# A change to a kernel

A Trainium2 kernel in raw Bass. Each change is traced through the code before it is run; then its result is given, and at the end why.

## The inputs

The reference program's inputs, by name, type and shape:

~~~text
x: float32 [2, 2048, 512]
ctx_1024: float32 [2, 77, 512]
mask_1x1xSxS2_ik0: int32 [1, 1, 2048, 77]
L0_attn_W_in: float32 [512, 2048]
L0_attn_b_in: float32 [2048]
L0_attn_W_xproj: float32 [1024, 32]
L0_attn_b_xproj: float32 [32]
L0_attn_W_dt: float32 [1024, 1024]
L0_attn_b_dt: float32 [1024]
L0_attn_W_out: float32 [1024, 512]
L0_attn_b_out: float32 [512]
L0_attn_A_log: float32 [1024, 16]
L0_attn_D_param: float32 [1024]
L0_xattn_wq_w: float32 [512, 512]
L0_xattn_wq_b: float32 [512]
L0_xattn_wk_w: float32 [512, 512]
L0_xattn_wk_b: float32 [512]
L0_xattn_wv_w: float32 [512, 512]
L0_xattn_wv_b: float32 [512]
L0_xattn_wo_w: float32 [512, 512]
L0_xattn_wo_b: float32 [512]
L0_ffn_W1: float32 [512, 2048]
L0_ffn_b1: float32 [2048]
L0_ffn_quantum_phases: float32 [2048]
L0_ffn_quantum_weights_real: float32 [2048]
L0_ffn_quantum_weights_imag: float32 [2048]
L0_ffn_W2: float32 [2048, 512]
L0_ffn_b2: float32 [512]
~~~

## The kernel

This version passes the check below. Parts that the changes do not touch are left out, as marked.

~~~python
import math
from contextlib import ExitStack
import concourse.bass as bass
from concourse import mybir
FP32 = mybir.dt.float32
FP16 = mybir.dt.float16
INT32 = mybir.dt.int32
ALU = mybir.AluOpType
ACT = mybir.ActivationFunctionType
AXIS_X = mybir.AxisListType.X
P = 128
BATCH, SEQ, D = 2, 2048, 512
TOKENS = BATCH * SEQ
KD = D // P
INNER, NSTATE = 1024, 16
NJ = INNER // P
CTX = 77
HEADS = 16
DK = D // HEADS
# ... lines 20 to 22 left out
CHUNKS = TOKENS // TC
# ... lines 24 to 26 left out
UNSCALE = 1.0 / W_SCALE
# ... lines 28 to 31 left out
TS = 512
NC = TOKENS // TS
PER_SEQ = SEQ // TS
QUADS = 4
PAIRS = NJ * 8
TOTAL = NC * PAIRS
H_GROUPS = 4
SUMS_BEHIND = 5
OUT_TILES = 16
W_OUT_AT, OUT_AT = 15, 24
def pieces_before(n):
    return n * (NJ * 3 + 1) + (2 if n else 0)
class Plan:
    def __init__(self, n):
        self.n = n
        self.base = max(n - 1, 0) * PAIRS
# ... lines 48 to 61 left out
        at, places = start, {}
        for name in self.order:
            long = name in ("dt4", "dt5", "dt6", "dt7") and 2 <= n < NC - 1 or name == "dt3" and 3 <= n < NC - 1
            count = 2 if name[0] in "uz" else 4 if long else 3
            places[name] = tuple(range(at, at + count))
            at += count
# ... lines 68 to 73 left out
class OutTile:
    def __init__(self, i):
        at = OUT_AT + i // 2 * 5 + i % 2 * 3
        self.pieces = {at + n: ks for n, ks in enumerate(((0, 4), (4, NJ)) if i % 2 else ((0, 3), (3, 6), (6, NJ)))}
        self.first, self.last = at, max(self.pieces)
OUTS = [OutTile(i) for i in range(OUT_TILES)]
def k_range(kn, places, place):
    cuts = {1: (0, kn), 2: (0, kn // 2, kn), 3: (0, 3, 6, kn), 4: (0, 2, 4, 6, kn)}[len(places)]
    i = places.index(place)
    return cuts[i], cuts[i + 1]
PLANS = [Plan(n) for n in range(NC)]
def producing(pair):
    c = pair // PAIRS
    return [(plan, pair - plan.base) for plan in PLANS[c:c + 2]]
def selective_scan_phase(nc, a):
    with ExitStack() as ctx:
        def sb(name, shape, dt=FP32):
            return ctx.enter_context(nc.sbuf_tensor(name, shape, dt))
        def ps(name, shape):
            return ctx.enter_context(nc.psum_tensor(name, shape, FP32))
        def sem(name):
            return ctx.enter_context(nc.semaphore(name))
# ... lines 96 to 100 left out
        w_xp = [sb(f"w_xp_{n}", [P, NJ, 2 * NSTATE], FP16) for n in ("high", "low")]
        b_in = sb("b_in", [P, 2 * NJ])
        b_dt = sb("b_dt", [P, NJ])
        b_xp = sb("b_xp", [2 * NSTATE, 1])
        d_skip = sb("d_skip", [P, NJ])
        decay = sb("decay", [P, NJ * NSTATE])
        carry = sb("carry", [P, NJ * NSTATE])
        zero = sb("zero", [P, 1])
        spread = sb("spread", [P, QUADS, P], FP16)
        gather = sb("gather", [P, QUADS, 32])
        spread_bc = sb("spread_bc", [2 * NSTATE, 2, P])
        x_t = sb("x_t", [P, 2, TS])
        x16 = [sb(f"x_{n}", [P, KD, TS], FP16) for n in ("high", "low")]
        u = sb("u", [P, NJ, TS])
        u16 = [sb(f"u_{n}", [P, NJ, TS], FP16) for n in ("high", "low")]
        zs = sb("zs", [P, 2, TS])
        w_xp32 = zs[:, 0, 0:NJ * 2 * NSTATE].rearrange("p (k n) -> p k n", k=NJ)
        uz = sb("uz", [P, 2, 2, TS])
        soft = sb("soft", [P, 2, TS])
        dt = sb("dt", [P, 2, TS])
        dt16 = sb("dt16", [P, 2, NJ, TS], FP16)
        dtu16 = sb("dtu16", [P, 2, NJ, TS], FP16)
# ... lines 123 to 128 stand in the diff
        y_ps = ps("y_ps", [P, TS])
        pj = ps("pj", [P, TS])
        s_w = [sem(f"a_weights_{n}_loaded") for n in range(6)]
        s_wh, s_wl = sem("a_weights_high"), sem("a_weights_low")
        s_small, s_const, s_decay = sem("a_small_loaded"), sem("a_constants"), sem("a_decay_ready")
        s_x = [sem("a_x_first_half"), sem("a_x_second_half")]
        s_xh, s_xl = sem("a_x_high"), sem("a_x_low")
        s_pj, s_ev = sem("a_projected"), sem("a_evacuated")
        s_us, s_uh, s_ul, s_uout = sem("a_u_silu"), sem("a_u_high"), sem("a_u_low"), sem("a_u_stored")
        s_zs, s_zout = sem("a_z_silu"), sem("a_z_stored")
        s_sexp, s_soft, s_dt, s_dtu = sem("a_soft_exp"), sem("a_soft_ln"), sem("a_dt_ready"), sem("a_dtu_ready")
        s_dhi, s_dlo = sem("a_dt_high"), sem("a_dt_low")
# ... lines 141 to 146 stand in the diff
        s_yout = [sem("a_y_stored_even"), sem("a_y_stored_odd")]
        s_wor, s_woh, s_wol = (sem(f"a_w_out_{n}") for n in ("loaded", "high", "low"))
        s_bcst, s_brep, s_crep = sem("a_bc_stored"), sem("a_b_replicated"), sem("a_c_replicated")
        s_yraw = [sem(f"a_y_tile_loaded_{g}") for g in range(4)]
        s_yh, s_yl, s_op, s_oe = sem("a_y_high"), sem("a_y_low"), sem("a_out_projected"), sem("a_out_evacuated")
        s_first = sem("a_first_rows_loaded")
        s_fb = sem("a_first_bias_added")
        s_ost = [sem("a_out_stored_even"), sem("a_out_stored_odd")]
# ... lines 155 to 158 left out
        stages = (h[:, 0, :, :], h[:, 1, :, :],
                  dt16[:, :, :, :].rearrange("p s j t -> p (s j t)").bitcast(FP32),
                  dtu16[:, :, :, :].rearrange("p s j t -> p (s j t)").bitcast(FP32),
                  h[:, 2, :, :], uz[:, :, :, :].rearrange("p s w t -> p (s w) t"))
        pieces = []
        for n, (name, cols) in enumerate((("w_in", slice(0, 512)), ("w_in", slice(512, 1024)),
                                          ("w_dt", slice(0, 512)), ("w_dt", slice(512, 1024)),
                                          ("w_in", slice(1024, 1536)), ("w_in", slice(1536, 2048)))):
            w, kn = (w_in, KD) if name == "w_in" else (w_dt, NJ)
            where = (slice(None), slice(None), cols)
# ... lines 169 to 178 stand in the diff
            def next_x(n, part):
                sp.wait_ge(s_xl, 2 * n + part)
                load_x(n, part, x_t)
            def store_u(n, part):
                sp.wait_ge(s_uh, 2 * n + part + 1)
                sp.dma_start(a["u_t"].rearrange("(j p) t -> p j t", p=P)[:, 4 * part:4 * part + 4, n * TS:(n + 1) * TS],
                             u[:, 4 * part:4 * part + 4, :]).then_inc(s_uout, 16)
            def store_z(n, pair):
                sp.wait_ge(s_zs, 4 * n + pair + 1)
                sp.dma_start(a["z_t"].rearrange("(j p) t -> p j t", p=P)[:, 2 * pair:2 * pair + 2, n * TS:(n + 1) * TS],
                             zs[:, :, :]).then_inc(s_zout, 16)
            def load_u(c, j):
# ... lines 191 to 194 left out
                sp.dma_start(uz[:, n % 2, 0, :], a["u_t"][j * P:(j + 1) * P, c * TS:(c + 1) * TS]).then_inc(s_ux[n % 2], 16)
            def load_z(c, j):
# ... lines 197 to 200 left out
                sp.dma_start(uz[:, n % 2, 1, :], a["z_t"][j * P:(j + 1) * P, c * TS:(c + 1) * TS]).then_inc(s_zx[n % 2], 16)
            def store_y(n):
                c, j = n // NJ, n % NJ
                sp.wait_ge(s_y, n + 1)
                sp.dma_start(a["y_t"][j * P:(j + 1) * P, c * TS:(c + 1) * TS], uz[:, n % 2, 1, :]).then_inc(s_yout[n % 2], 16)
            def replicate_bc(n):
# ... lines 207 to 209 left out
                if n >= 2:
                    sp.wait_ge(s_m1, (n - 1) * PAIRS)
                    sp.wait_ge(s_hc, (n - 1) * PAIRS)
                for w, (dst, done) in enumerate(((b_rep, s_brep), (c_rep, s_crep))):
                    for r in range(P // NSTATE):
                        sp.dma_start(dst[r * NSTATE:(r + 1) * NSTATE, n % 2, :], a["bc"][n, w * NSTATE:(w + 1) * NSTATE, :])\
                            .then_inc(done, 16)
# ... lines 217 to 223 left out
            sp.dma_start(decay[:, :], a["a_log"]).then_inc(s_small, 16)
# ... lines 225 to 243 left out
                store_y(1)
                load_u(0, 3)
                load_z(0, 3)
                store_z(0, 3)
                next_x(1, 1)
                store_y(2)
            def step(c, j):
# ... lines 251 to 256 stand in the diff
                    next_x(c + 1, 0)
                if j == 1:
                    store_z(c, 2)
                if j == 2:
                    store_z(c, 3)
                if more or j == 0:
                    store_y(c * NJ + j - 1)
                if more:
                    if j == 6:
                        replicate_bc(c + 1)
                    if j == 2:
                        next_x(c + 1, 1)
                    if j == 4:
                        store_u(c + 1, 0)
                    if j == 5:
# ... lines 272 to 277 stand in the diff
                    sp.wait_ge(s_wol, i + 1)
                else:
                    sp.wait_ge(s_yl, 2 * (i - 3))
                for r in range(2):
                    sp.dma_start(w_out_raw[:, 2 * g + r, :].rearrange("p (q t) -> p q t", q=4),
                                 a["y_t"].rearrange("(j p) t -> p j t", p=P)[:, 4 * r:4 * r + 4, i * P:(i + 1) * P])\
                        .then_inc(s_yraw[g], 16)
            def store_out_tile(i):
                sp.wait_ge(s_oe, i + 1)
                sp.dma_start(a["o"][i * P:(i + 1) * P, :], zs[:, i % 2, :]).then_inc(s_ost[i % 2], 16)
            def last_chunk(s):
                if s == OUT_AT - 2:
                    sp.wait_ge(s_pj, pieces_before(NC))
                    sp.wait_ge(s_dtu, NC * NJ)
                    sp.wait_ge(s_uout, 16 * 2 * NC)
# ... lines 293 to 296 left out
                    sp.wait_ge(s_xl, 2 * NC)
# ... lines 298 to 310 left out
            for c in range(NC):
                for j in range(4 if c == 0 else 0, NJ):
                    step(c, j)
                    if c == NC - 2 and j == 6:
                        sp.wait_ge(s_pj, PLANS[NC - 1].index("u7") + 1)
                        sp.dma_start(w_out_raw, a["w_out"].rearrange("(k p) n -> p k n", p=P)).then_inc(s_wor, 16)
                    if c == NC - 1:
# ... lines 318 to 323 left out
            store_y(NC * NJ - 1)
            for q in range(2):
                sp.wait_ge(s_yout[q], 16 * NC * NJ // 2)
        @block.tensor
        def _(pe):
            def rep_dt(pair):
                c, j, p = place(pair)
                n = c * NJ + j
# ... lines 332 to 344 stand in the diff
                    pe.wait_ge(s_dlo, c * NJ + j + 1)
                if pair >= 1:
                    pe.wait_ge(s_m1, pair)
                for s in range(2):
                    for o in range(2):
                        i = 2 * (p % 2) + o
                        last = nc.tensor.matmul(u_ps[:, o, :], spread[32 * i:32 * i + 32, p // 2, :],
                                                dtu16[32 * i:32 * i + 32, s, j, :], start=(s == 0), stop=(s == 1))
                last.then_inc(s_du, 1)
            def sums(g):
                c, j, q = g // 32, g % 32 // 4, g % 4
                if g < TOTAL // 2 - 1:
# ... lines 357 to 364 left out
                for i in range(4):
                    last = nc.tensor.matmul(y_ps[32 * i:32 * i + 32, :], gather[:, q, :], h[:, g % H_GROUPS, i, :],
# ... lines 367 to 374 left out
            def project(plan, name, w, col, x, k0, k1, kn, dst, width=P, free=None):
# ... lines 376 to 378 left out
                for k in range(k0, k1):
                    last = split_product(nc, dst, [part[:, k, col:col + width] for part in w],
# ... lines 381 to 386 left out
            def produce(plan, s):
# ... lines 388 to 402 left out
                if s in plan.bc:
                    pe.wait_ge(s_ul, 2 * n + 1 + min(plan.bc.index(s), 1))
                    project(plan, "bc", w_xp, 0, u16, *k_range(NJ, plan.bc, s), NJ, pj[0:2 * NSTATE, :], 2 * NSTATE)
            def keep_awake():
                pe.wait_ge(s_ev, pieces_before(NC))
                for k in range(6):
                    nc.tensor.matmul(pj[:, :], w_out[0][:, 0, 0:P], w_out[0][:, 0, :], start=True, stop=True)
            def out_piece(i, s):
                out = OUTS[i]
                k0, k1 = out.pieces[s]
                if s == out.first:
                    if i == 0:
                        pe.wait_ge(s_ev, pieces_before(NC))
# ... lines 416 to 421 left out
                for k in range(k0, k1):
                    tokens = slice(k % 4 * P, k % 4 * P + P)
# ... lines 424 to 434 left out
            for t in range(NJ):
                if t % 4 == 0:
                    pe.wait_ge(s_wl, 1 + t // 4)
                dst = r_ps[:, t, :] if t < 4 else u_ps[:, t - 4, :] if t < 6 else y_ps[:, :] if t == 6 else pj[:, :]
# ... lines 439 to 442 left out
            dt0_ps, bc_ps = r_ps[:, 0, :], r_ps[0:2 * NSTATE, 1, :]
            half = NJ // 2
            pe.wait_ge(s_ul, 1)
            pe.wait_ge(s_wl, 4)
            project(first, "dt0", w_dt, 0, u16, 0, half, NJ, dt0_ps, free=1)
            project(first, "bc", w_xp, 0, u16, 0, half, NJ, bc_ps, 2 * NSTATE, free=2)
            pe.wait_ge(s_ul, 2)
            project(first, "dt0", w_dt, 0, u16, half, NJ, NJ, dt0_ps)
            project(first, "bc", w_xp, 0, u16, half, NJ, NJ, bc_ps, 2 * NSTATE)
            project(first, "dt1", w_dt, P, u16, 0, half, NJ, pj[:, :], free=NJ)
# ... lines 453 to 461 stand in the diff
                if pair + 2 < TOTAL:
                    rep_dtu(pair + 2)
                for plan, s in producing(pair):
                    produce(plan, s)
                s = pair - (NC - 1) * PAIRS
                if PLANS[-1].dt[-1][-1] - PAIRS < s < OUT_AT:
                    if s == PLANS[-1].dt[-1][-1] - PAIRS + 1:
# ... lines 469 to 475 left out
                if pair + 2 < TOTAL:
                    rep_dt(pair + 2)
            sums(TOTAL // 2 - 2)
            sums(TOTAL // 2 - 1)
        @block.scalar
        def _(act):
# ... lines 482 to 488 left out
            def weights_high(n):
                act.wait_ge(s_w[n], 16)
                nc.scalar.activation(pieces[n][2], pieces[n][0], ACT.Copy, scale=W_SCALE).then_inc(s_wh, 1)
            def evacuate_u(plan, t):
# ... lines 493 to 497 left out
                nc.scalar.activation(u[:, t, :], pj[:, :], ACT.Identity, bias=b_in[:, t:t + 1], scale=UNSCALE)\
                    .then_inc(s_ev, 1)
            def silu_u(plan, t):
                tiles = slice(t - 1, t + 1)
# ... lines 502 to 504 left out
            def u_high(n, part):
                tiles = slice(4 * part, 4 * part + 4)
# ... lines 507 to 512 left out
            def evacuate_z(plan, t):
# ... lines 514 to 517 left out
                nc.scalar.activation(zs[:, t % 2, :], pj[:, :], ACT.Identity, bias=b_in[:, NJ + t:NJ + t + 1],
                                     scale=UNSCALE).then_inc(s_ev, 1)
# ... lines 520 to 523 left out
            def evacuate_bc(plan, src):
                act.wait_ge(s_pj, plan.index("bc") + 1)
                if plan.n >= 2:
                    act.wait_ge(s_bcst, 16 * (plan.n - 1))
                nc.scalar.activation(bc[:, :], src, ACT.Identity, bias=b_xp[:, 0:1], scale=UNSCALE).then_inc(s_ev, 1)
            def evacuate_b(plan, src):
                act.wait_ge(s_pj, plan.index("B") + 1)
                nc.scalar.activation(b_rep[:, 0, :], src, ACT.Copy).then_inc(s_ev, 1)
            def evacuate_c(plan, src):
                act.wait_ge(s_pj, plan.index("C") + 1)
# ... lines 534 to 539 stand in the diff
                nc.scalar.activation(dt[:, g % 2, :], src, ACT.Relu, bias=b_dt[:, t:t + 1], scale=UNSCALE)
                nc.scalar.activation(soft[:, g % 2, :], src, ACT.Abs, bias=b_dt[:, t:t + 1], scale=UNSCALE)\
                    .then_inc(s_ev, 1)
            def softplus(plan, t):
                g = plan.n * NJ + t
                act.wait_ge(s_ev, plan.index(f"dt{t}") + 1)
                nc.scalar.activation(soft[:, g % 2, :], soft[:, g % 2, :], ACT.Exp, scale=-1.0).then_inc(s_sexp, 1)
                act.wait_ge(s_sexp, g + 1)
                nc.scalar.activation(soft[:, g % 2, :], soft[:, g % 2, :], ACT.Ln, bias=1.0).then_inc(s_soft, 1)
            def dt_high(plan, t):
# ... lines 550 to 552 left out
                    act.wait_ge(s_wl, 6)
                if n:
                    act.wait_ge(s_rep, (n - 1) * PAIRS + 8 * t + 8)
                    act.wait_ge(s_du, (n - 1) * PAIRS + 8 * t + 8)
                nc.scalar.activation(dt16[:, 0, t, :], dt[:, g % 2, :], ACT.Copy)
                nc.scalar.activation(dtu16[:, 0, t, :], soft[:, g % 2, :], ACT.Copy).then_inc(s_dhi, 1)
            def exps(pair):
                c, j, p = place(pair)
# ... lines 561 to 571 stand in the diff
            def skip(n):
                act.wait_ge(s_ux[n % 2], 16 * (n // 2 + 1))
                nc.scalar.activation(uz[:, n % 2, 0, :], uz[:, n % 2, 0, :], ACT.Copy,
                                     scale=d_skip[:, n % NJ:n % NJ + 1]).then_inc(s_skip, 1)
            def before_exps(plan, s):
                for t in range(NJ):
                    if plan.n and s == plan.u[t][-1]:
                        evacuate_u(plan, t)
# ... lines 580 to 583 left out
                if plan.bc and s == plan.bc[-1]:
                    evacuate_bc(plan, pj[0:2 * NSTATE, :])
# ... lines 586 to 601 left out
            def w_out_high(q):
                if q == 0:
                    act.wait_ge(s_wor, 16)
                    act.wait_ge(s_pj, PLANS[NC - 1].index("z7") + 1)
                rows = slice(2 * q, 2 * q + 2)
                nc.scalar.activation(w_out[0][:, rows, :], w_out_raw[:, rows, :], ACT.Copy, scale=W_SCALE).then_inc(s_woh, 1)
            def y_high(i):
                g = i % 4
                if i == 0:
                    act.wait_ge(s_pj, pieces_before(NC))
# ... lines 612 to 615 left out
            def evacuate_out(i):
                act.wait_ge(s_op, i + 1)
                if i == 2:
                    act.wait_ge(s_zout, 16 * 4 * NC)
                if i >= 4:
                    act.wait_ge(s_ost[i % 2], 16 * (i // 2 - 1))
                nc.scalar.activation(zs[:, i % 2, :], pj[:, :], ACT.Copy, scale=UNSCALE).then_inc(s_oe, 1)
            first = PLANS[0]
            def evacuate_first_u(t):
                act.wait_ge(s_pj, t + 1)
                src = r_ps[:, t, :] if t < 4 else u_ps[:, t - 4, :] if t < 6 else y_ps[:, :] if t == 6 else pj[:, :]
                nc.scalar.activation(u[:, t, :], src, ACT.Silu, bias=b_in[:, t:t + 1], scale=UNSCALE).then_inc(s_ev, 1)
# ... lines 628 to 632 left out
            nc.scalar.activation(w_xp[0][:, :, :], w_xp32[:, :, :], ACT.Copy, scale=W_SCALE).then_inc(s_wh, 1)
            nc.scalar.activation(decay[:, :], decay[:, :], ACT.Exp).then_inc(s_decay, 1)
# ... lines 635 to 645 left out
            evacuate_dt(first, 0, r_ps[:, 0, :])
            softplus(first, 0)
            evacuate_bc(first, r_ps[0:2 * NSTATE, 1, :])
            dt_high(first, 0)
            evacuate_b(first, r_ps[:, 2, :])
            evacuate_c(first, r_ps[:, 3, :])
            act.wait_ge(s_decay, 2)
            exps(0)
            exps(1)
            weights_high(5)
            for pair in range(TOTAL):
                for plan, s in producing(pair):
                    before_exps(plan, s)
                s = pair - (NC - 1) * PAIRS
                for i in range(2, OUT_TILES):
                    if s == OUTS[i].last:
# ... lines 662 to 668 stand in the diff
                    after_exps(plan, q)
                if W_OUT_AT <= s < W_OUT_AT + 4:
                    w_out_high(s - W_OUT_AT)
                for i in range(OUT_TILES):
                    if s == OUTS[i].first - 2:
                        y_high(i)
        @block.vector
        def _(dve):
            def weights_low(high, stage, low, n):
                dve.wait_ge(s_wh, n + 1)
                nc.vector.scalar_tensor_tensor(low, stage, W_SCALE, high, ALU.mult, ALU.subtract).then_inc(s_wl, 1)
            def dbu(pair):
                c, j, p = place(pair)
# ... lines 682 to 685 left out
                elif pair % PAIRS == 0:
                    dve.wait_ge(s_brep, 16 * (P // NSTATE) * c)
                if g >= H_GROUPS:
                    dve.wait_ge(s_sum, g - H_GROUPS + 1)
                o = 2 * (pair % 2)
                nc.vector.tensor_tensor(h[:, g % H_GROUPS, o:o + 2, :], u_ps[:, :, :],
                                        b_rep[:, c % 2:c % 2 + 1, :].broadcast_to([P, 2, TS]), ALU.mult).then_inc(s_m1, 1)
            def scans(pair):
                c, j, p = place(pair)
# ... lines 695 to 707 stand in the diff
                nc.vector.tensor_tensor(uz[:, n % 2, 1, :], y_ps[:, :], uz[:, n % 2, 1, :], ALU.mult).then_inc(s_y, 1)
            def w_out_low(q):
                dve.wait_ge(s_woh, q + 1)
                rows = slice(2 * q, 2 * q + 2)
                nc.vector.scalar_tensor_tensor(w_out[1][:, rows, :], w_out_raw[:, rows, :], W_SCALE, w_out[0][:, rows, :],
                                               ALU.mult, ALU.subtract).then_inc(s_wol, 1)
            def x0_tile(i):
                dve.wait_ge(s_op, i + 1)
                if i == 0:
                    dve.wait_ge(s_first, 32)
                nc.vector.scalar_tensor_tensor(a["x0"][:, i, :], pj[:, :], UNSCALE, a["x0"][:, i, :], ALU.mult, ALU.add)\
# ... lines 719 to 725 left out
            nc.vector.tensor_scalar(decay[:, :], decay[:, :], -1.0, None, ALU.mult).then_inc(s_decay, 1)
# ... lines 727 to 733 left out
            nc.vector.tensor_tensor(dt[:, 0, :], dt[:, 0, :], soft[:, 0, :], ALU.add).then_inc(s_dt, 1)
            dve.wait_ge(s_dt, 1)
            nc.vector.tensor_tensor(soft[:, 0, :], dt[:, 0, :], u[:, 0, :], ALU.mult).then_inc(s_dtu, 1)
            dve.wait_ge(s_dhi, 1)
            nc.vector.tensor_tensor(dt16[:, 1, 0, :], dt[:, 0, :], dt16[:, 0, 0, :], ALU.subtract)
# ... lines 739 to 741 left out
            for pair in range(TOTAL):
                if pair + 1 < TOTAL:
# ... lines 744 to 747 left out
                s = pair - (NC - 1) * PAIRS
# ... lines 749 to 758 left out
            dve.wait_ge(s_carry, TOTAL)
            rows = h[:, (TOTAL - 1) // 2 % H_GROUPS, 2:4, :]
            nc.vector.tensor_tensor(rows, rows, c_rep[:, (NC - 1) % 2:(NC - 1) % 2 + 1, :].broadcast_to([P, 2, TS]), ALU.mult)\
                .then_inc(s_hl, 1)
            gate(NC * NJ - 1)
        @block.gpsimd
        def _(pool):
            def x_low(n, part):
                pool.wait_ge(s_xh, 2 * n + part + 1)
                ks = slice(2 * part, 2 * part + 2)
                nc.gpsimd.tensor_tensor(x16[1][:, ks, :], x_t[:, :, :], x16[0][:, ks, :], ALU.subtract).then_inc(s_xl, 1)
            def u_low(n, part, t0, t1):
                pool.wait_ge(s_uh, 2 * n + part + 1)
                tiles = slice(4 * part + t0, 4 * part + t1)
# ... lines 773 to 775 left out
            def dt_and_dtu(plan, t):
                g = plan.n * NJ + t
                pool.wait_ge(s_soft, g + 1)
                nc.gpsimd.tensor_tensor(dt[:, g % 2, :], dt[:, g % 2, :], soft[:, g % 2, :], ALU.add).then_inc(s_dt, 1)
                pool.wait_ge(s_dt, g + 1)
                pool.wait_ge(s_uh, 2 * plan.n + t // 4 + 1)
                nc.gpsimd.tensor_tensor(soft[:, g % 2, :], dt[:, g % 2, :], u[:, t, :], ALU.mult).then_inc(s_dtu, 1)
            def dt_low(plan, t):
                g = plan.n * NJ + t
                pool.wait_ge(s_dhi, g + 1)
                nc.gpsimd.tensor_tensor(dt16[:, 1, t, :], dt[:, g % 2, :], dt16[:, 0, t, :], ALU.subtract)
                nc.gpsimd.tensor_tensor(dtu16[:, 1, t, :], soft[:, g % 2, :], dtu16[:, 0, t, :], ALU.subtract)\
                    .then_inc(s_dlo, 1)
            def weigh(pair):
                c, j, p = place(pair)
                pool.wait_ge(s_carry, pair + 1)
                if pair == 0:
                    pool.wait_ge(s_ev, PLANS[0].index("C") + 1)
                elif pair % PAIRS == 0:
                    pool.wait_ge(s_crep, 16 * (P // NSTATE) * c)
                o = 2 * (pair % 2)
# ... lines 797 to 802 stand in the diff
                    if n and s == plan.x[part] + 1:
                        x_low(n, part)
                    if n and s == plan.u_high[part] + 1:
                        u_low(n, part, 0, 2)
                    if n and s == plan.u_high[part] + 2:
                        u_low(n, part, 2, 4)
                for t in range(NJ):
                    if n == 0 and t == 0:
# ... lines 811 to 821 left out
            nc.gpsimd.memset(zero[:, :], 0.0).then_inc(s_const, 1)
            nc.gpsimd.memset(spread[:, :, :], 0.0).then_inc(s_const, 1)
            x_low(0, 0)
            for i in range(4):
                pool.wait_ge(s_const, 2 + i)
                nc.gpsimd.affine_select(out=spread[:, :, :], in_=spread[:, :, :], compare_op=ALU.not_equal, fill=1.0,
                                        base=-32 * i, pattern=[[-8, QUADS], [-1, 8], [0, NSTATE]], channel_multiplier=1)\
# ... lines 829 to 831 left out
            nc.gpsimd.affine_select(out=spread_bc[:, :, :], in_=spread_bc[:, :, :], compare_op=ALU.not_equal, fill=1.0,
                                    base=0, pattern=[[-NSTATE, 2], [0, 8], [-1, NSTATE]], channel_multiplier=1)\
# ... lines 834 to 837 left out
            nc.gpsimd.affine_select(out=gather[:, :, :], in_=gather[:, :, :], compare_op=ALU.is_ge, fill=0.0,
                                    base=0, pattern=[[P, QUADS], [-NSTATE, 32]], channel_multiplier=1).then_inc(s_const, 1)
            pool.wait_ge(s_const, 10)
            nc.gpsimd.affine_select(out=gather[:, :, :], in_=gather[:, :, :], compare_op=ALU.is_ge, fill=0.0,
                                    base=NSTATE - 1, pattern=[[-P, QUADS], [NSTATE, 32]], channel_multiplier=-1)\
                .then_inc(s_const, 1)
            nc.gpsimd.memset(a["ident"][:, :], 0.0).then_inc(a["s_ident"], 1)
            pool.wait_ge(a["s_ident"], 1)
            nc.gpsimd.affine_select(out=a["ident"][:, :], in_=a["ident"][:, :], compare_op=ALU.not_equal, fill=1.0,
                                    base=0, pattern=[[-1, P]], channel_multiplier=1).then_inc(a["s_ident"], 1)
            pool.wait_ge(s_dt, 1)
            pool.wait_ge(s_dtu, 1)
            pool.wait_ge(s_dlo, 1)
# ... lines 851 to 856 stand in the diff
                for i in range(OUT_TILES):
                    for r in range(2):
                        if s == OUTS[i].first - 2 + r:
                            y_low(i, r)
                if s == OUT_AT:
                    pool.wait_ge(s_pj, pieces_before(NC))
                    nc.gpsimd.memset(a["kv_inputs"][-1], 1.0).then_inc(a["s_ones"], 1)
                if s == OUT_AT - 2:
                    pool.wait_ge(s_xl, 2 * NC)
# ... lines 866 to 873 left out
TWO_PI = 2.0 * math.pi
# ... lines 875 to 877 left out
def attention_ffn_phase(nc, a):
    with ExitStack() as ctx:
        def sb(name, shape, dt=FP32):
            return ctx.enter_context(nc.sbuf_tensor(name, shape, dt))
        def ps(name, shape):
            return ctx.enter_context(nc.psum_tensor(name, shape, FP32))
        def sem(name):
            return ctx.enter_context(nc.semaphore(name))
        ident = a["ident"]
        w_out = sb("w_out", [P, 2, NJ, D], FP16)
        w_q = sb("w_q", [P, 2, KD, D], FP16)
        w_o = sb("w_o", [P, 2, KD, D], FP16)
# ... lines 890 to 892 left out
        rows = sb("rows", [P, 3, D])
# ... lines 894 to 903 left out
        y16 = sb("y16", [P, 2, NJ, TC], FP16)
# ... lines 905 to 908 left out
        xa16 = sb("xa16", [P, 2, KD, TC], FP16)
        q_t = sb("q_t", [P, KD, TC])
        x2_16 = sb("x2_16", [P, 2, KD, TC], FP16)
# ... lines 912 to 922 left out
        act16 = sb("act16", [P, 2, NF, TC], FP16)
# ... lines 924 to 998 left out
        def _(sp):
# ... lines 1000 to 1012 left out
            def store_projection(i, src):
                sp.wait_ge(s_oe, i + 1)
                load(a["o"].rearrange("(t p) d -> p t d", p=P)[:, EARLY_OUT * NT + i:EARLY_OUT * NT + i + 1, :],
                     src.unsqueeze(1), s_ost)
# ... lines 1017 to 1023 left out
            def first():
# ... lines 1025 to 1030 left out
                for n, name in enumerate(("b_out", "b_o", "b_2")):
                    load(rows[:, n, :], a[name].broadcast_to([P, D]), s_rows)
# ... lines 1033 to 1083 left out
        def _(pe):
            mm = nc.tensor.matmul
            def transposes(src, dst, done):
# ... lines 1087 to 1089 left out
                last.then_inc(done, 1)
# ... lines 1091 to 1135 left out
            def values(batch, ks, bias):
# ... lines 1137 to 1139 left out
                if bias:
# ... lines 1141 to 1161 left out
            def scores(c, t, batch, lanes, ops):
# ... lines 1163 to 1170 left out
                for i in range(HU):
                    for lane in lanes:
                        rows_of = slice(lane * DK, (lane + 1) * DK)
# ... lines 1174 to 1298 left out
        def _(act):
            def weights_high(n):
# ... lines 1301 to 1309 left out
                nc.scalar.activation(pieces[n][2], pieces[n][0], ACT.Copy, scale=W_SCALE).then_inc(s_whi, 1)
            def deviation(n, i, count):
                act.wait_ge(s_mv[n], count)
                nc.scalar.activation(std[:, i, :], mv[:, i, :, 1], ACT.Sqrt, bias=eps[:, 0:1]).then_inc(s_sd[n], 1)
# ... lines 1314 to 1323 left out
            def queries_out(c, tiles):
                for t in tiles:
# ... lines 1326 to 1329 left out
                    nc.scalar.activation(q_t[:, t, :], sps_by_k[:, t, :], ACT.Identity, bias=b_q[:, t:t + 1],
                                         scale=UNSCALE * DK ** -0.5).then_inc(s_q, 1)
# ... lines 1332 to 1338 left out
            def out_evacuated(i, psum):
# ... lines 1340 to 1342 left out
                nc.scalar.activation(o_out[:, :] if i < OPS_FIRST * NT else out_ring[i % NT], psum[:, i % NT, :], ACT.Copy,
                                     scale=UNSCALE).then_inc(s_oe, 1)
            def ring_stored(m):
                act.wait_ge(s_ost, (m + 1) * NT * 16)
            def keys_out():
                act.wait_ge(s_kvp, 1)
                for t in range(KD):
                    last = nc.scalar.activation(k_t[:, :, t, :], keys_psum(t).rearrange("p (b n) -> p b n", b=BATCH),
                                                ACT.Identity, bias=a["b_k"][:, t:t + 1])
# ... lines 1352 to 1356 left out
            def hid_out(b, n):
                act.wait_ge(s_actl, b * NU + max(n - 2, 0))
                act.wait_ge(s_hp, b * NF + 2 * n + 2)
                for i in range(2):
                    f = 2 * n + i
                    nc.scalar.activation(arg[:, n % 3, i, :], fps[:, n % 2, i, :], ACT.Identity,
                                         bias=turns[:, f:f + 1], scale=UNSCALE * 0.1 / TWO_PI)
                for i in range(2):
                    f = 2 * n + i
                    last = nc.scalar.activation(hid[:, n % 3, i, :], fps[:, n % 2, i, :], ACT.Identity,
                                                bias=b_1[:, f:f + 1], scale=UNSCALE)
                last.then_inc(s_h, 1)
            def sine(b, n):
                act.wait_ge(s_fr, b * NU + n + 1)
                nc.scalar.activation(arg[:, n % 3, :, :], arg[:, n % 3, :, :], ACT.Sin, scale=6.283185).then_inc(s_sin, 1)
# ... lines 1372 to 1376 left out
            def exps(c, t):
                act.wait_ge(s_sma, c * NT * 2 + 2 * t + 2)
                nc.scalar.activation(pr[:, t, :, :], pr[:, t, :, :], ACT.Exp).then_inc(s_pexp, 1)
# ... lines 1380 to 1386 left out
            def values_high(c, t):
# ... lines 1388 to 1390 left out
                tokens = slice(t * P, (t + 1) * P)
                nc.scalar.activation(xa16[:, 0, :, tokens], tr_of_tile[:, t, :, :], ACT.Copy).then_inc(s_av, 1)
            def first():
# ... lines 1394 to 1422 left out
                nc.scalar.activation(tmp[:, 0:2, :], tmp[:, 0:2, :], ACT.Sin, scale=6.283185).then_inc(s_par, 1)
# ... lines 1424 to 1518 left out
        def _(dve):
# ... lines 1520 to 1524 left out
            def weights_low(n):
# ... lines 1526 to 1529 left out
                nc.vector.scalar_tensor_tensor(pieces[n][3], pieces[n][0], W_SCALE, pieces[n][2], ALU.mult, ALU.subtract)\
                    .then_inc(s_wlo, 1)
            def low_of(src, dst, high_done, count, done):
                dve.wait_ge(high_done, count)
                nc.vector.tensor_tensor(dst[:, 1, :, :], src, dst[:, 0, :, :], ALU.subtract).then_inc(done, 1)
            def residual_wo(c, par, t):
# ... lines 1536 to 1540 left out
                nc.vector.scalar_tensor_tensor(x2[:, par, t, :], sps[:, t, :], UNSCALE, x1[:, par, t, :], ALU.mult, ALU.add)\
                    .then_inc(s_rwo, 1)
            def residual_w2(d, par):
                dve.wait_ge(s_xb2, d + 1)
                for t in range(NT):
                    dve.wait_ge(s_w2, d * NT + t + 1)
                    nc.vector.scalar_tensor_tensor(x2[:, par, t, :], nat[:, t, :], UNSCALE, x2[:, par, t, :], ALU.mult, ALU.add)\
# ... lines 1548 to 1560 left out
            def normalize(n, i, c, x, into=None):
# ... lines 1562 to 1564 left out
                for t in range(NT):
                    nc.vector.tensor_scalar((x if into is None else into)[:, t, :], x[:, t, :], mv[:, i, t, 0:1], rstd[:, i, t:t + 1],
                                            ALU.subtract, ALU.mult).then_inc(s_x[n], 1)
            def fraction(b, n):
                dve.wait_ge(s_h, b * NU + n + 1)
                nc.vector.tensor_scalar(whole[:, n % 2, :, :], arg[:, n % 3, :, :], ROUND, ROUND, ALU.add, ALU.subtract)\
# ... lines 1571 to 1574 left out
            def mix(b, n):
                dve.wait_ge(s_sin, b * NU + n + 1)
                for i in range(2):
                    f = 2 * n + i
                    nc.vector.scalar_tensor_tensor(hid[:, n % 3, i, :], arg[:, n % 3, i, :], gain[:, f:f + 1],
                                                   hid[:, n % 3, i, :], ALU.mult, ALU.add).then_inc(s_mix, 1)
# ... lines 1581 to 1584 left out
            def mask(c):
                dve.wait_ge(s_mask, (c + 1) * 16)
                nc.vector.tensor_scalar(cap[:, :, :], mask_i[:, :, :], 0.0, KEPT, ALU.not_equal, ALU.mult).then_inc(s_cap, 1)
                dve.wait_ge(s_cap, c * 2 + 1)
                nc.vector.tensor_scalar(cap[:, :, :], cap[:, :, :], MASKED, None, ALU.add).then_inc(s_cap, 1)
            def masked(c, t, lanes):
                for lane in lanes:
# ... lines 1592 to 1595 left out
                    nc.vector.tensor_tensor(pr[:, t, HU * lane:HU * (lane + 1), :],
                                            sps[:, unit % 2, 0:HU * CTX].rearrange("p (h k) -> p h k", k=CTX),
                                            cap[:, t:t + 1, :].broadcast_to([P, HU, CTX]), ALU.min).then_inc(s_sc, 1)
# ... lines 1599 to 1601 left out
            def less_maximum(c, t):
                dve.wait_ge(s_sma, c * NT * 2 + 2 * t + 1)
                nc.vector.tensor_tensor(pr[:, t, :, :], pr[:, t, :, :],
                                        smax[:, t, :].unsqueeze(2).broadcast_to([P, HEADS, CTX]), ALU.subtract)\
                    .then_inc(s_sma, 1)
            def exp_sums(c, t):
                dve.wait_ge(s_pexp, c * NT + t + 1)
                nc.vector.tensor_reduce(ssum[:, t, :], pr[:, t, :, :], AXIS_X, ALU.add).then_inc(s_ss, 1)
            def probabilities(c, t):
# ... lines 1611 to 1613 left out
                nc.vector.tensor_tensor(pr[:, t, :, :], pr[:, t, :, :],
                                        sinv[:, t, :].unsqueeze(2).broadcast_to([P, HEADS, CTX]), ALU.mult).then_inc(s_pn, 1)
            def values_low(c, t):
                dve.wait_ge(s_av, c * NT + t + 1)
                tokens = slice(t * P, (t + 1) * P)
                nc.vector.tensor_tensor(xa16[:, 1, :, tokens], tr_of_tile[:, t, :, :], xa16[:, 0, :, tokens], ALU.subtract)\
                    .then_inc(s_avl, 1)
            def first():
# ... lines 1622 to 1627 left out
                nc.vector.tensor_scalar(b_q[:, :], b_q[:, :], DK ** -0.5, None, ALU.mult).then_inc(s_bq, 1)
# ... lines 1629 to 1644 left out
                link(nc.vector.tensor_scalar(tmp[:, 2, :], theta[:, :], 1.0 / TWO_PI, ROUND, ALU.mult, ALU.add))
                link(nc.vector.tensor_scalar(tmp[:, 2, :], tmp[:, 2, :], ROUND, None, ALU.subtract))
                link(nc.vector.scalar_tensor_tensor(theta[:, :], tmp[:, 2, :], -6.28125, theta[:, :], ALU.mult, ALU.add))
                link(nc.vector.scalar_tensor_tensor(theta[:, :], tmp[:, 2, :], -(TWO_PI - 6.28125), theta[:, :], ALU.mult, ALU.add))
                link(nc.vector.tensor_scalar(turns[:, :], theta[:, :], 1.0 / TWO_PI, None, ALU.mult))
                link(nc.vector.tensor_scalar(tmp[:, 0, :], turns[:, :], 0.25, None, ALU.add))
                link(nc.vector.tensor_copy(tmp[:, 1, :], turns[:, :]))
                for i in range(2):
                    link(nc.vector.tensor_scalar(tmp[:, 2, :], tmp[:, i, :], ROUND, ROUND, ALU.add, ALU.subtract))
# ... lines 1654 to 1657 left out
                link(nc.vector.scalar_tensor_tensor(turns[:, :], b_1[:, :], 0.1 / TWO_PI, turns[:, :], ALU.mult, ALU.add))
# ... lines 1659 to 1664 left out
                link(nc.vector.tensor_tensor(tmp[:, 0, :], tmp[:, 0, :], w_re[:, :], ALU.mult))
                link(nc.vector.tensor_tensor(tmp[:, 1, :], tmp[:, 1, :], w_im[:, :], ALU.mult))
                link(nc.vector.tensor_tensor(tmp[:, 0, :], tmp[:, 0, :], tmp[:, 1, :], ALU.add))
                link(nc.vector.tensor_scalar(tmp[:, 0, :], tmp[:, 0, :], 0.1, None, ALU.mult))
                nc.vector.tensor_tensor(gain[:, :], tmp[:, 0, :], w_im[:, :], ALU.mult).then_inc(s_parv, 1)
# ... lines 1670 to 1778 left out
        def _(pool):
            def row(n):
                return rows[:, n:n + 1, :].broadcast_to([P, NT, D])
            def o_bias(c):
                pool.wait_ge(s_oin, c * 16)
                nc.gpsimd.tensor_tensor(o_in[:, :, :], o_in[:, :, :], row(0), ALU.add).then_inc(s_ob, 1)
            def x1_sum(c, par):
                pool.wait_ge(s_ob, c)
                pool.wait_ge(s_xin, c * 16)
                nc.gpsimd.tensor_tensor(x1[:, par, :, :], x1[:, par, :, :], o_in[:, :, :], ALU.add).then_inc(s_x1, 1)
            def x1_bias(c, par):
                pool.wait_ge(s_x1tp, c + 1)
                nc.gpsimd.tensor_tensor(x1[:, par, :, :], x1[:, par, :, :], row(1), ALU.add).then_inc(s_xb1, 1)
            def x2_bias(b, par):
                pool.wait_ge(s_x2tp, b + 1)
                nc.gpsimd.tensor_tensor(x2[:, par, :, :], x2[:, par, :, :], row(2), ALU.add).then_inc(s_xb2, 1)
# ... lines 1795 to 1828 left out
def program(nc, a):
    with ExitStack() as ctx:
        def sb(name, shape, dt=FP32):
            return ctx.enter_context(nc.sbuf_tensor(name, shape, dt))
        region = sb("region", [P, 8 * 2 * 2048], FP16)
# ... lines 1834 to 1858 left out
def kernel(**inputs):
# ... lines 1860 to 1866 left out
    x = arr("x").reshape(TOKENS, D)
    arrays = {
# ... lines 1869 to 1875 left out
        "a_log": arr("L0_attn_A_log").reshape(NJ, 4, 4, 8, NSTATE).transpose(3, 4, 0, 2, 1).reshape(P, NJ * NSTATE), "d_param": columns(arr("L0_attn_D_param")),
# ... lines 1877 to 1881 left out
        "w_1": arr("L0_ffn_W1"), "b_1": columns(arr("L0_ffn_b1")),
        "theta": columns(arr("L0_ffn_quantum_phases")),
        "w_re": columns(arr("L0_ffn_quantum_weights_real")), "w_im": columns(arr("L0_ffn_quantum_weights_imag")),
        "w_2": arr("L0_ffn_W2"), "b_2": arr("L0_ffn_b2").reshape(1, -1),
    }
    nc = bacc.Bacc("TRN2", target_bir_lowering=False, num_devices=1)
    aps, sent = {}, {}
    for name, value in arrays.items():
# ... lines 1890 to 1895 stand in the diff
    aps["y_t"] = nc.dram_tensor("y_t_dram", (INNER, TOKENS), FP32, kind="Internal").ap()
    aps["out"] = nc.dram_tensor("result", (TOKENS, D), FP32, kind="ExternalOutput").ap()
    program(nc, aps)
    r = run_bass_kernel_spmd(nc, [sent], core_ids=[0])
    return r.results[0]["result"].reshape(BATCH, SEQ, D)
~~~

## The check

Each version is built for the chip and then run in the instruction-level simulator with its race detector on. The run must end, and the outputs must be finite and agree with the reference within bounds. A version can fail by a data race, a semaphore race, a deadlock, NaN or inf, wrong values, a read of memory that it has not written, or a refusal by the build. The simulator fills memory that was never written with NaN and refuses most reads of bytes that still belong to an earlier tile.

## Change 1, to the kernel above

~~~diff
--- before.py
+++ after.py
@@ -123,6 +123,7 @@
         bc = sb("bc", [2 * NSTATE, TS])
         b_rep = sb("b_rep", [P, 2, TS])
         c_rep = sb("c_rep", [P, 2, TS])
+        joint = sb("joint", [P, NJ, 2, 2, QUADS])
         h = sb("h", [P, H_GROUPS, 4, TS])
         r_ps = ps("r_ps", [P, 4, TS])
         u_ps = ps("u_ps", [P, 2, TS])
@@ -141,6 +142,8 @@
         s_rep, s_du = sem("a_dt_spread"), sem("a_dtu_spread")
         s_da, s_m1, s_scan, s_carry = sem("a_da_ready"), sem("a_dbu_ready"), sem("a_scanned"), sem("a_carry_saved")
         s_hl = sem("a_last_hc_ready")
+        s_joint, s_jst, s_jld = sem("a_joint_column_ready"), sem("a_joint_dt_stored"), sem("a_joint_dt_loaded")
+        s_jmul, s_jexp = sem("a_joint_dt_scaled"), sem("a_joint_decay_ready")
         s_hc, s_sum, s_y, s_skip = sem("a_hc_ready"), sem("a_summed"), sem("a_y_ready"), sem("a_skip_ready")
         s_ux = [sem("a_u_reloaded_even"), sem("a_u_reloaded_odd")]
         s_zx = [sem("a_z_reloaded_even"), sem("a_z_reloaded_odd")]
@@ -169,10 +172,27 @@
             stage = stages[n] if kn == KD else stages[n].rearrange("p (k n) -> p k n", k=kn)
             pieces.append((stage, a[name].rearrange("(k p) n -> p k n", p=P)[where], w[0][where], w[1][where]))
         x_stages = (x_t, soft)
+        no_decay = zero[0:32, :].bitcast(FP16)[:, 0:1]
         def place(pair):
             return pair // PAIRS, pair % PAIRS // 8, pair % 8
+        def continued(n):
+            return n % PER_SEQ != 0
+        def joints_before(n):
+            return n - (n + PER_SEQ - 1) // PER_SEQ
         @block.sync
         def _(sp):
+            def joint_dt(n, t):
+                if n >= NC or not continued(n):
+                    return
+                done = joints_before(n) * NJ + t
+                sp.wait_ge(s_dt, n * NJ + t + 1)
+                sp.dma_start(a["dt_first"][n, t, :].rearrange("(c r) -> r c", c=8),
+                             dt[:, (n * NJ + t) % 2, 0:1], allow_slow_non_contiguous=True).then_inc(s_jst, 16)
+                sp.wait_ge(s_jst, 16 * (done + 1))
+                if done >= NJ:
+                    sp.wait_ge(s_joint, (done - NJ + 1) * 8)
+                sp.dma_start(joint[:, t, :, :, :].rearrange("p h o q -> p (h o q)"), a["dt_first"][n, t, :].rearrange("(c r) -> c r", c=8).unsqueeze(1)
+                             .broadcast_to([8, NSTATE, 16])).then_inc(s_jld, 16)
             def load_x(n, part, stage):
                 sp.dma_start(stage[:, :, :], a["x_t"].rearrange("(k p) t -> p k t", p=P)
                              [:, 2 * part:2 * part + 2, n * TS:(n + 1) * TS]).then_inc(s_x[part], 16)
@@ -251,6 +271,12 @@
                 more = c + 1 < NC
                 load_u(c, j)
                 load_z(c, j)
+                if j == 7:
+                    joint_dt(c + 1, 0)
+                if j == 1:
+                    joint_dt(c, 3)
+                if j == 2 and c == 1:
+                    joint_dt(c, 4)
                 if j == 6 and more:
                     store_z(c + 1, 0)
                 if j == 0 and more:
@@ -272,6 +298,16 @@
                         store_u(c + 1, 1)
                     if j == 7:
                         store_z(c + 1, 1)
+                        joint_dt(c + 1, 1)
+                if j == 0:
+                    joint_dt(c, 2)
+                if j == 1 and c != 1:
+                    joint_dt(c, 4)
+                if j == 2:
+                    joint_dt(c, 5)
+                if j == 3:
+                    joint_dt(c, 6)
+                    joint_dt(c, 7)
             def load_y_tile(i):
                 g = i % 4
                 if i < 4:
@@ -332,13 +368,15 @@
                 if p == 0:
                     pe.wait_ge(s_dlo, n + 1)
                 if pair >= 2:
-                    pe.wait_ge(s_scan, 2 * pair - 2)
+                    pe.wait_ge(s_scan, pair - 1)
                 for s in range(2):
                     for o in range(2):
                         i = 2 * (p % 2) + o
-                        last = nc.tensor.matmul(r_ps[:, 2 * (pair % 2) + o, :], spread[32 * i:32 * i + 32, p // 2, :],
-                                                dt16[32 * i:32 * i + 32, s, j, :], start=(s == 0), stop=(s == 1))
+                        last = nc.tensor.matmul(r_ps[:, 2 * (pair % 2) + o, o:TS], spread[32 * i:32 * i + 32, p // 2, :],
+                                                dt16[32 * i:32 * i + 32, s, j, o:TS], start=(s == 0), stop=(s == 1))
                 last.then_inc(s_rep, 1)
+            def joint_decay_zero(bank):
+                nc.tensor.matmul(r_ps[:, bank, 0:1], spread[0:32, 0, :], no_decay, start=True, stop=True)
             def rep_dtu(pair):
                 c, j, p = place(pair)
                 if p == 0:
@@ -453,9 +491,11 @@
             pe.wait_ge(s_const, 8)
             for w in range(2):
                 spread_state(first, w, r_ps[:, 2 + w, :])
+            joint_decay_zero(1)
             rep_dt(0)
             rep_dtu(0)
             pe.wait_ge(s_ev, first.index("C") + 1)
+            joint_decay_zero(3)
             rep_dt(1)
             rep_dtu(1)
             for pair in range(TOTAL):
@@ -534,6 +574,9 @@
                 nc.scalar.activation(c_rep[:, 0, :], src, ACT.Copy).then_inc(s_ev, 1)
             def evacuate_dt(plan, t, src=pj[:, :]):
                 g = plan.n * NJ + t
+                n = (g - 2) // NJ
+                if g >= 2 and continued(n):
+                    act.wait_ge(s_jst, 16 * (joints_before(n) * NJ + (g - 2) % NJ + 1))
                 act.wait_ge(s_pj, plan.index(f"dt{t}") + 1)
                 if g >= 2:
                     act.wait_ge(s_dlo, g - 1)
@@ -561,11 +604,27 @@
                 act.wait_ge(s_rep, pair + 1)
                 for o in range(2):
                     col = j * NSTATE + 2 * p + o
-                    bank = r_ps[:, 2 * (pair % 2) + o, :]
+                    bank = r_ps[:, 2 * (pair % 2) + o, o:TS]
                     nc.scalar.activation(bank, bank, ACT.Exp, scale=decay[:, col:col + 1]).then_inc(s_da, 1)
+            def joint_decay(pair):
+                c, j, p = place(pair)
+                if continued(c) and p == 0:
+                    act.wait_ge(s_jmul, joints_before(c) * NJ + j + 1)
+                    nc.scalar.activation(joint[:, j, :, 1, :], joint[:, j, :, 1, :], ACT.Exp).then_inc(s_jexp, 1)
+            def joint_column(pair):
+                c, j, p = place(pair)
+                if continued(c):
+                    if p == 0:
+                        act.wait_ge(s_jexp, joints_before(c) * NJ + j + 1)
+                    act.wait_ge(s_m1, pair + 1)
+                    act.wait_ge(s_carry, pair - PAIRS + 1)
+                    col = j * NSTATE + 2 * p + 1
+                    at = h[:, pair // 2 % H_GROUPS, 2 * (pair % 2) + 1, 0:1]
+                    nc.scalar.activation(at, joint[:, j, p % 2, 1, p // 2:p // 2 + 1], ACT.Identity, bias=at, scale=carry[:, col:col + 1])\
+                        .then_inc(s_joint, 1)
             def save_carry(pair):
                 c, j, p = place(pair)
-                act.wait_ge(s_scan, 2 * pair + 2)
+                act.wait_ge(s_scan, pair + 1)
                 o = 2 * (pair % 2)
                 nc.scalar.activation(carry[:, j * NSTATE + 2 * p:j * NSTATE + 2 * p + 2],
                                      h[:, pair // 2 % H_GROUPS, o:o + 2, TS - 1], ACT.Copy).then_inc(s_carry, 1)
@@ -662,7 +721,9 @@
                         evacuate_out(i)
                 save_carry(pair)
                 if pair + 2 < TOTAL:
+                    joint_decay(pair + 2)
                     exps(pair + 2)
+                    joint_column(pair + 2)
                 if pair % 8 == 3:
                     skip(pair // 8)
                 for plan, q in producing(pair):
@@ -695,13 +756,15 @@
                 dve.wait_ge(s_m1, pair + 1)
                 if c % PER_SEQ:
                     dve.wait_ge(s_carry, pair - PAIRS + 1)
-                for o in range(2):
-                    col = j * NSTATE + 2 * p + o
-                    dve.wait_ge(s_da, 2 * pair + o + 1)
-                    row = h[:, pair // 2 % H_GROUPS, 2 * (pair % 2) + o, :]
-                    start = carry[:, col:col + 1] if c % PER_SEQ else zero[:, 0:1]
-                    nc.vector.tensor_tensor_scan(row, r_ps[:, 2 * (pair % 2) + o, :], row, start, ALU.mult, ALU.add)\
-                        .then_inc(s_scan, 1)
+                dve.wait_ge(s_da, 2 * pair + 2)
+                if continued(c):
+                    dve.wait_ge(s_joint, joints_before(c) * PAIRS + pair % PAIRS + 1)
+                o = 2 * (pair % 2)
+                col = j * NSTATE + 2 * p
+                rows = h[:, pair // 2 % H_GROUPS, o:o + 2, :].rearrange("p o t -> p (o t)")
+                start = carry[:, col:col + 1] if continued(c) else zero[:, 0:1]
+                nc.vector.tensor_tensor_scan(rows, r_ps[:, o:o + 2, :].rearrange("p o t -> p (o t)"), rows, start,
+                                             ALU.mult, ALU.add).then_inc(s_scan, 1)
             def gate(n):
                 dve.wait_ge(s_sum, 4 * n + 4)
                 dve.wait_ge(s_zx[n % 2], 16 * (n // 2 + 1))
@@ -797,6 +860,13 @@
                 rows = h[:, pair // 2 % H_GROUPS, o:o + 2, :]
                 nc.gpsimd.tensor_tensor(rows, rows, c_rep[:, c % 2:c % 2 + 1, :].broadcast_to([P, 2, TS]), ALU.mult)\
                     .then_inc(s_hc, 1)
+            def joint_dt_scaled(pair):
+                c, j, p = place(pair)
+                if continued(c) and p == 0:
+                    done = joints_before(c) * NJ + j
+                    pool.wait_ge(s_jld, 16 * (done + 1))
+                    odd = decay[:, j * NSTATE:(j + 1) * NSTATE].rearrange("p (q h o) -> p h q o", q=QUADS, h=2)[:, :, :, 1]
+                    nc.gpsimd.tensor_tensor(joint[:, j, :, 1, :], joint[:, j, :, 1, :], odd, ALU.mult).then_inc(s_jmul, 1)
             def produce(plan, s):
                 n = plan.n
                 for part in range(2):
@@ -851,6 +921,8 @@
             for pair in range(TOTAL):
                 if pair < TOTAL - 1:
                     weigh(pair)
+                if pair + 5 < TOTAL:
+                    joint_dt_scaled(pair + 5)
                 for plan, s in producing(pair):
                     produce(plan, s)
                 s = pair - (NC - 1) * PAIRS
@@ -1890,6 +1962,7 @@
         sent[f"dram_{name}"] = np.ascontiguousarray(value)
         aps[name] = nc.dram_tensor(f"dram_{name}", value.shape, mybir.dt.from_np(value.dtype), kind="ExternalInput").ap()
     aps["bc"] = nc.dram_tensor("bc_dram", (TOKENS // 512, 2 * NSTATE, 512), FP32, kind="Internal").ap()
+    aps["dt_first"] = nc.dram_tensor("dt_first_dram", (TOKENS // 512, NJ, P), FP32, kind="Internal").ap()
     aps["u_t"] = nc.dram_tensor("u_t_dram", (INNER, TOKENS), FP32, kind="Internal").ap()
     aps["z_t"] = nc.dram_tensor("z_t_dram", (INNER, TOKENS), FP32, kind="Internal").ap()
     aps["o"] = nc.dram_tensor("o_dram", (TOKENS, D), FP32, kind="Internal").ap()
~~~

### Trace

1. The hunks, in order.
 - Buffers: `joint` is [128, 8, 2, 2, 4] fp32, 512 B per partition. Five semaphores are new: `s_joint, s_jst, s_jld, s_jmul, s_jexp`.
 - Helpers: `no_decay`, `continued`, `joints_before`.
 - Sync: `joint_dt` stores column 0 of a `dt` slot to DRAM `dt_first` and reloads it, replicated, into `joint`; `step` gains calls to it.
 - Tensor: `rep_dt` writes columns `o:TS` and waits for half the old `s_scan` count; `joint_decay_zero` writes column 0 of banks 1 and 3 of `r_ps`.
 - Scalar: `evacuate_dt` gains an `s_jst` wait; `exps` covers `o:TS`; `joint_decay` and `joint_column` are new; `save_carry` waits for half the old count.
 - Vector: two scans of 512 become one of 1024.
 - Pool: `joint_dt_scaled`.
 - Host: DRAM tensor `dt_first`, (8, 8, 128).

2. The scan's arithmetic. The joined row runs o=0, then o=1, so element 512 must drop the o=0 state and start from the o=1 carry. Column 0 of the o=1 bank holds decay 0, so state = 0*state + h[col 0]. `joint_column` adds exp(dt*A)*carry to h[col 0], using `carry[:, col:col + 1]` with odd col. For c = 0 and c = 4, which are not continued, h[col 0] alone is right, since the carry is zero. The arithmetic holds.

3. Does the zero survive? `rep_dt` with o=1 writes `1:TS` and `exps` rewrites `1:TS`, so in the printed scan loop nothing touches column 0 again. `start=True` clears the written bits of the bank but not its data, as the Trainium skill's PSUM page says, and column 0 is only read by the scan. The s=1 matmul accumulates on columns 1 to 511, where s=0 set the bits. `joint_decay_zero(3)` follows `pe.wait_ge(s_ev, first.index("C") + 1)`, the evacuation of bank 3. `no_decay` is [32, 1] fp16, the first half of an fp32 zero; its memset is the first `s_const` increment, and `pe.wait_ge(s_const, 8)` stands before. This closes.

4. Counts of `s_scan`. It now rises once per pair. `rep_dt(pair)` waits `pair - 1`, so for pair 2 it waits 1, which is scan 0 done, the last reader of those banks. `save_carry(pair)` waits `pair + 1`. Pair 511 waits 512, which is the total. The counts agree.

5. The layout which `joint` needs. `spread` is filled at channel = 32*i + 8*q + c on output row 16*c + state, with i = 2*h + o. So the channel is 8*r + c, where r = (h, o, q) runs over 16 and c over 8. Row 16*c + state of `joint` must hold, at free index r, dt of channel 8*r + c. `joint[:, j, p % 2, 1, p // 2]` picks h = p%2, o = 1, q = p//2, consistent with it. The odd columns of `decay` are j*16 + 2*p + 1 with p = 2*q + h, so the split "(q h o)" is right.

6. The store in `joint_dt`: the destination is `a["dt_first"][n, t, :].rearrange("(c r) -> r c", c=8)`. 128 = 8*16, so the view is [r, c] = [16, 8] with steps 1 and 16. The source is [128, 1]. In element order channel 8*r + c goes to address 16*c + r. So DRAM holds a [c, r] array, eight rows of sixteen, and the load should read row c, broadcast over the 16 states. Whether a [128, 1] source may meet a [16, 8] destination by element count is not shown.

7. The load in `joint_dt`: `a["dt_first"][n, t, :].rearrange("(c r) -> c r", c=8).unsqueeze(1)` then `.broadcast_to([8, NSTATE, 16])`. Does the shape fit? With c=8, r is 16; "c r" gives [8, 16]; `unsqueeze(1)` gives [8, 1, 16]. The target is [8, 16, 16]. Dimension 1 goes 1 to 16 legally. Dimension 0 stays 8 and dimension 2 stays 16. The target [8, 16, 16] fits a [8, 1, 16] view, which is the order c, r.

8. Is this line reached while building? `step(0, 7)` calls `joint_dt(1, 0)`: n = 1 < 8, and `continued(1)` is true as 1 % 4 = 1. done = 0, so the `s_joint` wait is skipped, and the DMA's operands are formed in Python. The broadcast is evaluated there, before any simulation. Other uses of the call, such as `b_rep[:, c % 2:c % 2 + 1, :].broadcast_to([P, 2, TS])`, only widen a size-1 dimension. The steps give [8, 16, 16] with steps 16, 0, 1 over the 128 values, reaching at most 7*16 + 15 = 127. That is inside the 128 of this (n, t).

9. Remaining places, briefly. Reuse of `joint[:, t]`: for done = 8 the load waits `s_joint` 8, the eight columns of tile 0; this closes. Reuse of a `dt` slot: `evacuate_dt` for g waits for the store of g-2, at `16 * (joints_before(n) * NJ + (g - 2) % NJ + 1)`; stores run in order on sync, each waited for before its reload, so the counts cannot mix. The order of `joint_dt` calls is 0 and 1 at j = 7 of the previous chunk, 2 at j = 0, then 3 and 4 at j = 1 (4 at j = 2 for c = 1), 5 at j = 2, and 6 and 7 at j = 3, so `done` ascends.

10. `joint_column` and the scan: the wait on `s_m1` covers h's writer, the wait on `s_carry` (pair - 64 + 1) covers the carry, and `s_jexp` covers the factor. The scan waits `s_joint` at `joints_before(c) * PAIRS + pair % PAIRS + 1`; for pair 64 that is 1. Operands are [128, 1] fp32 in SBUF on Scalar, which are legal. `joint_dt_scaled` on Pool uses SBUF only.

11. Weighing. The semaphore counts and the zero column hold where printed. The likely fault is in `joint_dt`: whether its [128, 1] source may meet a [16, 8] destination by element count is not shown, and this is met on the first call, during the build. The forecast is that the build refuses the kernel.

Verdict before the run: the build refuses it (chance of passing: 4 in 100).

### Result

The version failed with a data race.

~~~text
PsumBankConflict: PSUM bank conflict (core 0): PE WRITE(r_ps) and the earlier PE WRITE(r_ps) both use PSUM bank 1, partitions 0-31, and nothing orders them: the earlier instruction is PE instruction #159 and engine PE is only synchronized with PE instructions through #144. PSUM collision: two Tensor Engine matmuls from different row tiles (stationary operands at SBUF partitions 0 and 32, tiling mode 32x128) write the same PSUM bank quadrant (partitions 0-127 and 0-127) without ordering. The PE array runs different row tiles of one tiling mode concurrently; on trn2 this is NRT error 1004 (PSUM_COLLISION) at 4 or more fp32 columns per matmul and silently wrong sums at 1-2 columns.
Prior Instruction I-1345 :  PE Matmult out=[dt.float32@r_ps_set+512:[[2048, 128], [1, 1]]] in=[dt.float16@zero_set:[[2, 32], [1, 1]], dt.float16@spread_set:[[512, 32], [1, 128]]] start_tensor_calc=True stop_tensor_calc=True tile_size=(32, 128) tile_position=(0, 0) 
Current Instruction I-1348 :  PE Matmult out=[dt.float32@r_ps_set+513:[[2048, 128], [1, 511]]] in=[dt.float16@dt16_set+262145:[[8192, 32], [1, 511]], dt.float16@spread_set+16384:[[512, 32], [1, 128]]] start_tensor_calc=True stop_tensor_calc=False tile_size=(32, 128) tile_position=(32, 0) 
~~~

## Trying a fix

The message names PE I-1345, the write of `joint_decay_zero(1)` to column 0 of bank 1: its operands `spread[0:32, 0, :]` and `no_decay` start at partition 0. I-1348 is `rep_dt(0)` with s=0, o=1: i = 2*0+1 = 1, so it reads partitions 32 to 63 and writes columns 1 to 511 of that bank. Distinct columns of one bank do not separate row tiles, and no semaphore orders the two writes. The added zeroing matmul set this off. Bank 3 has the same slip: `joint_decay_zero(3)` starts at 0, and `rep_dt(1)` uses i = 3, partitions 96 to 127. A repair can order the two writes or put them on one row tile. Reading the zero's operands from partition 32*bank gives both banks the latter, so queue order suffices and no new wait is needed.

~~~diff
--- before.py
+++ after.py
@@ -173,5 +173,4 @@
             pieces.append((stage, a[name].rearrange("(k p) n -> p k n", p=P)[where], w[0][where], w[1][where]))
         x_stages = (x_t, soft)
-        no_decay = zero[0:32, :].bitcast(FP16)[:, 0:1]
         def place(pair):
             return pair // PAIRS, pair % PAIRS // 8, pair % 8
@@ -377,5 +376,7 @@
                 last.then_inc(s_rep, 1)
             def joint_decay_zero(bank):
-                nc.tensor.matmul(r_ps[:, bank, 0:1], spread[0:32, 0, :], no_decay, start=True, stop=True)
+                rows = slice(32 * bank, 32 * bank + 32)
+                nc.tensor.matmul(r_ps[:, bank, 0:1], spread[rows, 0, :], zero[rows, :].bitcast(FP16)[:, 0:1],
+                                 start=True, stop=True)
             def rep_dtu(pair):
                 c, j, p = place(pair)
~~~

Bank 1 is now zeroed from partition 32 and bank 3 from partition 96, the row tiles that every later `rep_dt` matmul into those banks uses. The banks' earlier contents are evacuated first, and the moving values are still zeros, so column 0 stays 0. No count or space changes. The main risk is a fault hidden behind this one: the store that step 6 questions could give wrong values, or the `dt` stores could form a wait cycle. Chance of passing: 77 in 100.

The patched version failed with a semaphore race.

~~~text
SemaphoreRace: Pool (I-21858) waits for semaphore $143 a_joint_dt_loaded >= 48, which can be met by SP (I-189) (incremented it to 48) and also by SP (I-199) (incremented it to 64): on hardware the wait may pass after either.
~~~

### A second try, on top of the first

The first cause was right: the bank conflict is gone, and a fault that it hid now shows. `joint_dt_scaled` on Pool waits for `s_jld` (`a_joint_dt_loaded`) at 16*(done+1), which is 48 for done = 2. SP I-189 is the reload of tile 2 of chunk 1 and raises the count to 48; SP I-199 is the reload of tile 3 and raises it to 64. `joint_dt` waits for each store through `s_jst`, but not for the reload before it, so both reloads can be in flight. Increments of tile 3's engines can then fill the 48 before tile 2 has landed. The added reload with one shared semaphore set this off. A repair must order each reload after the increments that earlier waits count: a wait on SP for 16*done. It serves every tile and chunk; `s_jst` already has its equivalent.

~~~diff
--- before.py
+++ after.py
@@ -189,4 +189,6 @@
                              dt[:, (n * NJ + t) % 2, 0:1], allow_slow_non_contiguous=True).then_inc(s_jst, 16)
                 sp.wait_ge(s_jst, 16 * (done + 1))
+                if done:
+                    sp.wait_ge(s_jld, 16 * done)
                 if done >= NJ:
                     sp.wait_ge(s_joint, (done - NJ + 1) * 8)
~~~

Step 9 found that `done` ascends, so exactly `done` reloads precede each call and the new wait asks for their full total. Every increment past Pool's count then follows the increments it counted. The wait depends only on DMAs already issued, so it adds no cycle. The unused `s_jst` risk is closed by its own wait. Wrong values from the replicated load, or another fault later in the run, remain possible. Chance of passing: 80 in 100.

The patched version passed the check.

The passing run confirms both repairs together; it was not made on a chip. Each cures its fault: the zeros share their banks' row tile, and each reload follows the previous one. With the new wait at most one reload is in flight. The second try's "A repair must order each reload after the increments that earlier waits count" is too strict: a reload ordered after Pool's wait itself would be safe as well. The second forecast's "unused `s_jst` risk" is wrong: `s_jst` is used, by `joint_dt` and `evacuate_dt`. "Evacuated first" rests, for bank 1, on left-out lines of `spread_state`.

## Why change 1 failed

Two rules decide the case. The message and the Trainium skill's PSUM page give the first: different row tiles may not write one bank and quadrant at once, and software must order them. The passing kernel's `rep_dt` already kept each bank to one row tile.

The second concerns `s_jld`. A DMA's increments come from several engines that finish independently, so with two reloads in flight, the later one's early increments can complete the count for the earlier one. A later increment is safe if it is ordered after the wait, or after the increments that the wait counted. The new wait supplies the latter. `s_jld` is new, and before the change there was no reload of `dt` values.

A run on a chip could go wrong too: for writes from different row tiles into one bank and quadrant that page measured error 1004 or silently wrong sums. This 1-column against 511-column pair was not run on one.

The trace in hindsight. Step 3 went wrong. It closed `joint_decay_zero` on data and written bits ("nothing touches column 0 again") and on waits for earlier evacuations, and did not ask what orders the new matmul against the next one on the same engine. Step 11 repeated the error in saying that the zero column holds where printed.

Step 9 showed that the `s_jst` counts cannot mix, because each store is waited for, but did not put the same question to `s_jld`. Nor did step 10, which rests `joint_column` on the factor that the reload feeds. Step 11's statement that the semaphore counts hold is therefore false for `s_jld`.

Step 11 rested the verdict on a build refusal in `joint_dt`, over the [128, 1] source against a [16, 8] destination. The first run got past the build, which refutes the refusal, and the patched version passed with those operands untouched. Forecasting the refusal leaned on unknown behaviour.

To carry over. When a matmul with fewer than 128 stationary rows is added to a PSUM bank, compare its start partition with that of every unsynchronized matmul of the same tiling mode into the same bank and quadrants; disjoint columns and queue order do not protect different row tiles of one tiling mode. When DMAs share a semaphore, check for each wait the increments which it did not count: one is safe if it is ordered after the wait, or after the increments which it counted.
